# A change to a kernel

A Trainium2 kernel in raw Bass. Each change is traced through the code before it is run; then its result is given, and at the end why.

## The inputs

From the reference program:

~~~python
kernel_name = 'mk_prb_d2_jaxref_r8_7497d0'
~~~

The reference program's inputs, by name, type and shape:

~~~text
L0_attn_x: float32 [1, 2048, 128]
L0_attn_wq: float32 [1024, 128]
L0_attn_w_kv_down: float32 [64, 128]
L0_attn_w_k_up: float32 [1024, 64]
L0_attn_w_v_up: float32 [1024, 64]
L0_attn_wo: float32 [128, 1024]
L0_ffn_weight: float32 [128, 128]
L0_ffn_ln_gamma: float32 [128]
L0_ffn_ln_beta: float32 [128]
L1_attn_q_weight: float32 [128, 16, 8]
L1_attn_v_weight: float32 [128, 16, 8]
L1_attn_out_w: float32 [128, 128]
L1_attn_out_b: float32 [128]
L1_ffn_cn_w1: float32 [128, 128]
L1_ffn_cn_b1: float32 [128]
L1_ffn_cn_w2: float32 [128, 64]
L1_ffn_cn_b2: float32 [64]
L1_ffn_cn_w3: float32 [64, 32]
L1_ffn_cn_b3: float32 [32]
L1_ffn_cn_w4: float32 [32, 1]
L1_ffn_cn_b4: float32 [1]
L1_ffn_gc_w1: float32 [128, 64]
L1_ffn_gc_b1: float32 [64]
L1_ffn_gc_w2: float32 [64, 32]
L1_ffn_gc_b2: float32 [32]
L1_ffn_gc_w3: float32 [32, 1]
L1_ffn_gc_b3: float32 [1]
L1_ffn_adaptive_range: float32 [1]
~~~

## The kernel

This version passes the check below. Parts that the changes do not touch are left out, as marked.

~~~python
from contextlib import ExitStack
import concourse.bass as bass
from concourse import mybir
F32 = mybir.dt.float32
BF16 = mybir.dt.bfloat16
F16 = mybir.dt.float16
I32 = mybir.dt.int32
ALU = mybir.AluOpType
ACT = mybir.ActivationFunctionType
AX = mybir.AxisListType
P = 128
S = 2048
D = 128
H = 16
HD = 64
L = 64
PAIRS = H // 2
CH = 512
NCH = S // CH
NT = S // P
UNITS = sum((4 * c + 4) // 2 for c in range(NCH))
LAG = 3
# ... lines 23 to 28 stand in the diff
SUM_SCALE = 32.0
TWIST_SIGNS = (1.0, -1.0, -1.0, 1.0)
NEG = -1.0e30
LN_EPS, FFN_EPS, EPS, QB = 1e-5, 1e-3, 1e-5, 128.0
CYCLES = 3
UNIT = [(c, k) for c in range(NCH) for k in range(0, 4 * c + 4, 2)]
CHUNK_END = {u: c for u, (c, k) in enumerate(UNIT) if k == 4 * c + 2}
PIECES = [(t, k, min(CH, (t + 1) * P - k)) for t in range(NT) for k in range(0, (t + 1) * P, CH)]
# ... lines 37 to 47 stand in the diff
        e, p = divmod((w + AHEAD) * PER_SLOT, MAXES)
        return [(e, p + j) for j in range(PER_SLOT)] if e < 2 or more else []
    first, second, last = [], [], []
    for e, p in pieces(w - 1):
        if p in CHUNK_MAXED:
# ... lines 53 to 60 stand in the diff
            (last if kind == "sum" else first).append((kind, CHUNK_END[u], e))
    return first, second, last
def plan(slots, first, more):
    n, uses = first, {}
    for w in slots:
        uses[w] = []
        for place in works_of_slot(w, more):
            uses[w].append([(*use, n + j) for j, use in enumerate(place)])
            n += len(place)
# ... lines 70 to 76 stand in the diff
def pool_units(g):
    return g // SLOTS * len(POOL_UNITS) + sum(p < g % SLOTS for p in POOL_UNITS)
BODY = plan(range(START, SLOTS + START), 0, True)
LAST = plan(range(START, SLOTS + START), 0, False)
BEFORE = len(PROLOGUE) + len(in_order(plan(range(START), 0, True)))
FIRST = (len(in_order(BODY)) - BEFORE) % WORK_BANKS
PEELED = plan(range(START), FIRST + len(PROLOGUE), True)
FFN_AFTER = (13, 15, 17, 19)
# ... lines 85 to 91 stand in the diff
        def ps(name, shape):
            return ctx.enter_context(nc.psum_tensor(name, shape, F32))
        def sem(name):
            return ctx.enter_context(nc.semaphore(name))
        ST = ps("ST", [P, 3, CH])
        WK = ps("WK", [P, WORK_BANKS, CH])
        OU = ps("OU", [P, CH])
        RS = ps("RS", [P, CH])
        X = sb("X", [P, NT, D])
# ... lines 101 to 103 left out
        XH = sb("XH", [P, S], F16)
        XL = sb("XL", [P, S], F16)
        LT = sb("LT", [P, S], F16)
# ... lines 107 to 116 stand in the diff
        CO = sb("CO", [P, cols.shape[1]])
        RW = sb("RW", [1, rows.shape[1]])
        QS = sb("QS", [P, 2, S], F16)
        QM = sb("QM", [HD + 1, 2, S], F16)
        KK = sb("KK", [P, 2, S], F16)
        KL = sb("KL", [HD + 1, 2, S], F16)
        SG = sb("SG", [P, 4, S], F16)
        PR = sb("PR", [P, PBUF, 2, CH])
        PL = sb("PL", [P, PBUF, 2, CH], F16)
        SUMS = sb("SUMS", [P, 2, 2, CH])
        SUMH = sb("SUMH", [P, 2, 2, CH], F16)
# ... lines 128 to 138 left out
        AM = sb("AM", [P, 6])
        AMG = sb("AMG", [P, 6])
        EX = sb("EX", [P, 6])
        IV = sb("IV", [P, 6])
        SC = sb("SC", [P, 8])
# ... lines 144 to 146 left out
        IDH = sb("IDH", [P, P], F16)
        MK = sb("MK", [P, 2, P], BF16)
        SEL = sb("SEL", [P, 1])
        SELB = sb("SELB", [P, 1], BF16)
        EPSC = sb("EPSC", [P, 2])
# ... lines 152 to 159 stand in the diff
        ZT = XNT
# ... lines 161 to 166 stand in the diff
        S0 = XN[:, :, :].rearrange("p (c t) d -> p c (t d)", c=NCH)
        H3 = PR[:, 2, 1, :]
        TH = PL[:, :, :, :].bitcast(F32).rearrange("p b j n -> p b (j n)")
        B4 = (ST[:, 0, :], ST[:, 1, :], ST[:, 2, :], WK[:, 2, :])
# ... lines 171 to 174 left out
        NB = (WK[:, 0, :], WK[:, 1, :], OU[:, :], RS[:, :])
# ... lines 176 to 181 left out
        x_in, w_in, m_in = sem("x_in"), sem("w_in"), sem("m_in")
        t_in, g_in = sem("t_in"), sem("g_in")
        dve = sem("dve_chain")
        pool = sem("pool_chain")
        var_ready, std_ready = sem("var_ready"), sem("std_ready")
        xn_ready, xnt_ready, xt_copied = sem("xn_ready"), sem("xnt_ready"), sem("xt_copied")
        split_ready, am_ready, amg_ready = sem("split_ready"), sem("am_ready"), sem("amg_ready")
        iv_ready, wd_ready, w0_high, w0_ready = sem("iv_ready"), sem("wd_ready"), sem("w0_high"), sem("w0_ready")
        latt_ready, latt_high, latt_used = sem("latt_ready"), sem("latt_high"), sem("latt_used")
        lats_ready, lats_high, lats_used = sem("lats_ready"), sem("lats_high"), sem("lats_used")
        gg_ready, gg_scale, gg_high, gg_used = sem("gg_ready"), sem("gg_scale"), sem("gg_high"), sem("gg_used")
        w_scaled, w_high, w_low = sem("w_scaled"), sem("w_high"), sem("w_low")
        const_ready, kl_ready = sem("const_ready"), sem("kl_ready")
        rd2_ready, z_scaled = sem("rd2_ready"), sem("z_scaled")
        z_ready, zt_ready, zt_copied = sem("z_ready"), sem("zt_ready"), sem("zt_copied")
        zmax_ready, zmaxg_ready, wf_ready = sem("zmax_ready"), sem("zmaxg_ready"), sem("wf_ready")
        ffn_ready = sem("ffn_ready")
# ... lines 199 to 204 stand in the diff
        piece_done, mneg_ready, mparts_ready = sem("piece_done"), sem("mneg_ready"), sem("mparts_ready")
        mt_copied, mrow_stacked = sem("mt_copied"), [sem("mrow_stacked0"), sem("mrow_stacked1")]
        scores_ready, probs_ready = sem("scores_ready"), sem("probs_ready")
        low_probs, low_probs_pool = sem("low_probs"), sem("low_probs_pool")
        ou_copied, rs_copied, sums_high, sums_low = sem("ou_copied"), sem("rs_copied"), sem("sums_high"), sem("sums_low")
        unit_summed = sem("unit_summed")
        rl_ready, acc_ready = sem("rl_ready"), sem("acc_ready")
        x1_stats, x1_std, x1n, x1t, x1t_copied = (sem("x1_stats"), sem("x1_std"), sem("x1n"), sem("x1t"),
                                                  sem("x1t_copied"))
        m1_ready, m1_copied = sem("m1_ready"), sem("m1_copied")
        gc_mm, gc_act, gc_done = sem("gc_mm"), sem("gc_act"), sem("gc_done")
        layer1, layer2, layer3, layer4 = sem("layer1"), sem("layer2"), sem("layer3"), sem("layer4")
        h1_ready, h2_ready, h3_ready, th_ready = sem("h1_ready"), sem("h2_ready"), sem("h3_ready"), sem("th_ready")
        s0_ready = sem("s0_ready")
# ... lines 219 to 224 stand in the diff
            return (2 * (w % SLOTS) + j - 2 * START) % (2 * SLOTS) % 3
        def bank_read(kind, a, e, i):
            if kind == "rope":
                return rope_copied, i * ROPES + a + 1
            if kind == "max":
                return piece_done, i * (2 * MAXES) + e * MAXES + a + 1
            chunks = i * (2 * NCH) + e * NCH + a
            if kind == "mrow":
                return mt_copied, chunks + 1
            return (rl_ready, chunks + 1) if kind == "sum" else (acc_ready, chunks + NCH + 1)
        @block.sync
        def _(sp):
            sp.dma_start(X[:, :, :], x.rearrange("(t p) d -> p t d", p=P)).then_inc(x_in, 16)
# ... lines 238 to 248 stand in the diff
                sp.dma_start(WV[:, :, half, :], wv.rearrange("(h d) l -> d h l", d=HD)).then_inc(g_in, 16)
            sp.dma_start(WO[:, :, :], woT.rearrange("(h d) m -> d h m", d=HD)).then_inc(g_in, 16)
            def stack_q(slot, i, pair_):
                n = pair_ * (2 * NCH)
                q0 = slot * HD
                sp.wait_ge(high_ready, i * (2 * NCH) + (n + NCH))
                sp.wait_ge(low_ready, i * (2 * NCH) + (n + NCH))
                if pair_:
                    sp.wait_ge(scores_ready, 2 * (i * SLOTS + (slot + 1) * UNITS))
                sp.dma_start(QS[0:HD, slot, :], SG[q0:q0 + HD, 0, :]).then_inc(stacked[slot], 16)
                sp.dma_start(QS[HD:P, slot, :], SG[q0:q0 + HD, 1, :]).then_inc(stacked[slot], 16)
            def stack_k(slot, i, pair_):
                n, q0 = pair_ * (2 * NCH), slot * HD
                sp.wait_ge(high_ready, i * (2 * NCH) + (n + 2 * NCH))
                sp.dma_start(KK[0:HD, slot, :], SG[q0:q0 + HD, 2, :]).then_inc(stacked[slot], 16)
                sp.dma_start(KK[HD:P, slot, :], SG[q0:q0 + HD, 2, :]).then_inc(stacked[slot], 16)
                sp.dma_start(QM[0:HD, slot, :], SG[q0:q0 + HD, 0, :]).then_inc(stacked_low[slot], 16)
                sp.wait_ge(low_ready, i * (2 * NCH) + (n + 2 * NCH))
                sp.dma_start(KL[0:HD, slot, :], SG[q0:q0 + HD, 3, :]).then_inc(stacked_low[slot], 16)
            def mrow(i, e, c):
                sp.wait_ge(mt_copied, i * (2 * NCH) + e * NCH + c + 1)
                sp.dma_start(QM[HD:HD + 1, e % 2, c * CH:(c + 1) * CH], MT[:, c % 2, :]).then_inc(mrow_stacked[c % 2], 16)
            for slot in range(2):
                stack_q(slot, 0, 0)
                stack_k(slot, 0, 0)
# ... lines 274 to 283 stand in the diff
                    stack_k(0, i, 1)
                for e, c in ((1, 3),) + (((2, 0), (2, 1)) if more else ()):
                    mrow(i, e, c)
                if more:
# ... lines 288 to 290 left out
            with sp.Fori(0, PAIRS - 1) as i:
                pair(i, True)
            pair(PAIRS - 1, False)
            for n in range(CYCLES * NCH):
                c = n % NCH
                cs = slice(c * CH, (c + 1) * CH)
                if n < NCH:
                    sp.wait_ge(x1t_copied, c + 1)
                else:
                    sp.wait_ge(cn_out, n - NCH + 1)
# ... lines 301 to 304 left out
            for c in range(NCH):
                sp.wait_ge(y_done, c + 1)
                sp.dma_start(out.rearrange("(t p) d -> p t d", p=P)[:, 4 * c:4 * c + 4, :],
                             X[:, 4 * c:4 * c + 4, :]).then_inc(stored, 16)
            sp.wait_ge(stored, 16 * NCH)
        @block.tensor
        def _(pe):
# ... lines 312 to 353 left out
            def ffn(c):
# ... lines 355 to 358 left out
                    pe.wait_ge(acc_ready, c - 1)
                for t in range(4):
                    mm = pe.matmul(FFN_BANKS[c][:, t * P:(t + 1) * P],
# ... lines 362 to 373 stand in the diff
                    mm = pe.matmul(bank, w(WQL), XH[:, cs], start=False, stop=True)
                else:
                    pe.matmul(bank, w(WKH), LT[:, cs], start=True, stop=False)
                    mm = pe.matmul(bank, w(WKL), LT[:, cs], start=False, stop=True)
                mm.then_inc(rope_ready, 1)
            def max_piece(p, n, slot):
                t, k, w = PIECES[p]
                bank = WK[:, bank_of(n), 0:w]
# ... lines 382 to 384 left out
                if diagonal:
                    mm = pe.matmul(WK[:, bank_of(n), w - P:w], IDB[:, :], MK[:, 0, :], start=False, stop=True)
# ... lines 387 to 429 left out
            def sums(e, c, n):
                rows_ = HD if c == 0 else P
                for t in range(4):
                    for part in (SUMH, SUML):
                        mm = pe.matmul(WK[:, bank_of(n), t:t + 1], part[0:rows_, c % 2, 1, t * P:(t + 1) * P],
                                       SELB[0:rows_, :], start=part is SUMH, stop=part is SUML, skip_group_check=True)
                mm.then_inc(sum_ready, 1)
            def outs(e, c, n, i):
                at = bass.ds(i * (2 * D) + e * D, D) if not isinstance(i, int) else slice((2 * i + e) * D, (2 * i + e + 1) * D)
                for t in range(4):
                    o, ts = WK[:, bank_of(n), t * P:(t + 1) * P], slice(t * P, (t + 1) * P)
# ... lines 441 to 444 left out
            def pair(i, slots, more, before=None):
                units = i * SLOTS
# ... lines 447 to 453 stand in the diff
                        pe.wait_ge(piece_done, i * (2 * MAXES) + PIECES_BEFORE)
                        pe.wait_ge(mt_copied, i * (2 * NCH) + ROWS_BEFORE)
                    else:
                        was, b, f = used[-WORK_BANKS][:3]
# ... lines 458 to 464 stand in the diff
                        if a == 0:
                            pe.wait_ge(stacked[e % 2], i * 64 + 64 * (e // 2 + 1))
                        max_piece(a, n, e % 2)
                    elif kind == "sum":
# ... lines 469 to 472 left out
                for w, (first, second, last) in slots.items():
                    g = w + LAG
                    made = g < SLOTS or more
                    for use in first:
                        work(*use)
# ... lines 478 to 496 left out
                    for use in last:
                        work(*use)
            pe.wait_ge(const_ready, 1)
            for n, (kind, a) in enumerate(PROLOGUE):
                if n >= WORK_BANKS:
                    was, b = PROLOGUE[n - WORK_BANKS]
                    pe.wait_ge({"rope": rope_product, "max": piece_done, "mrow": mt_copied}[was], b + 1)
                if kind == "rope":
                    if n == 0:
                        pe.wait_ge(w0_ready, 2)
# ... lines 507 to 519 stand in the diff
                    if a == 0:
                        pe.wait_ge(stacked[0], 64)
                    max_piece(a, n + FIRST, 0)
                    if a in FFN_AFTER:
                        ffn(FFN_AFTER.index(a))
# ... lines 525 to 542 left out
            pe.wait_ge(ou_copied, H * NCH)
            pe.wait_ge(rs_copied, H * NCH)
            pe.wait_ge(probs_ready, 2 * H * UNITS)
            pe.wait_ge(acc_ready, H * NCH + NCH)
            def layer_1(n):
                cs = slice(n % NCH * CH, (n % NCH + 1) * CH)
# ... lines 549 to 631 left out
        def _(v):
# ... lines 633 to 646 left out
            for t in range(NT):
                last = v.bn_stats(ST6[:, t, :], X[:, t, :])
# ... lines 649 to 654 left out
            for t in range(NT):
                v.tensor_scalar(XN[:, t, :], X[:, t, :], MV[:, t, 0:1], RD[:, t:t + 1],
                                ALU.subtract, ALU.mult).then_inc(xn_ready, 1)
            link(v.tensor_tensor(RD2[:, :], MV[:, :, 1], RD[:, :], ALU.mult))
# ... lines 659 to 667 stand in the diff
            v.tensor_copy(IDH[:, :], mat(IDENT))
            v.tensor_copy(MK[:, 0, :], mat(MASK_QK))
            v.tensor_copy(MK[:, 1, :], mat(MASK_KQ)).then_inc(const_ready, 1)
            def powers_of_two(a, b):
# ... lines 672 to 674 left out
                return v.reciprocal(IV[:, a:b], EX[:, a:b])
# ... lines 676 to 678 left out
            v.tensor_scalar(WT[:, 0:P], mat(WD2), IV[:, 1:2], None, ALU.mult).then_inc(wd_ready, 1)
            v.wait_ge(m1_ready, 1)
            v.tensor_tensor(M1[:, 0, :], RS[:, 0:D], mat(BLK), ALU.mult).then_inc(m1_copied, 1)
            for c in range(NCH):
                cs = slice(c * CH, (c + 1) * CH)
                v.wait_ge(xt_copied, c + 1)
# ... lines 685 to 692 stand in the diff
                v.tensor_tensor(LT[L:P, cs], B4[c][L:P, :], LT[L:P, cs], ALU.subtract).then_inc(latt_used, 1)
            v.wait_ge(m1_ready, 2)
            v.tensor_copy(M1[:, 1, :], RS[:, 0:D]).then_inc(m1_copied, 1)
            link(v.tensor_scalar(SC[:, 1:2], EX[:, 0:1], EX[:, 1:2], HD ** -0.5, ALU.mult, ALU.mult))
            v.tensor_scalar(SC[:, 0:1], SC[:, 1:2], EX[:, 2:3], None, ALU.mult)
            def z_part_1():
                v.wait_ge(zt_copied, NCH)
                v.tensor_reduce(AM[:, 0:1], ZT[:, :], AX.X, ALU.max, apply_absolute_value=True)\
                    .then_inc(zmax_ready, 1)
            def z_part_2():
                v.wait_ge(zmaxg_ready, 1)
                link(v.reciprocal(SC[:, 2:3], AMG[:, 0:1]))
                link(v.tensor_scalar(SC[:, 2:3], SC[:, 2:3], QB, None, ALU.mult))
                link(v.tensor_scalar(ZT[:, :], ZT[:, :], SC[:, 2:3], QB - EPS, ALU.mult, ALU.min))
                v.tensor_scalar(ZT[:, :], ZT[:, :], EPS - QB, None, ALU.max).then_inc(z_ready, 1)
            def other_weights():
# ... lines 709 to 711 left out
                v.tensor_reduce(AM[:, 5:6], mat(W_FFN), AX.X, ALU.add, apply_absolute_value=True).then_inc(am_ready, 1)
            def scales():
                v.wait_ge(amg_ready, 3)
                link(powers_of_two(3, 5))
                v.tensor_scalar(SC[:, 6:7], IV[:, 3:4], IV[:, 4:5], None, ALU.mult).then_inc(gg_scale, 1)
# ... lines 717 to 724 left out
                v.tensor_scalar(WT[:, P:2 * P], WT[:, P:2 * P], -12582912.0, None, ALU.add).then_inc(wf_ready, 1)
                link(v.tensor_scalar(SC[:, 5:6], AMG[:, 0:1], SC[:, 3:4], 1.0 / QB, ALU.mult, ALU.mult))
            def gg_lows():
                for q in range(4):
                    at = slice(q * CH, (q + 1) * CH)
                    v.wait_ge(gg_high, q + 1)
                    v.scalar_tensor_tensor(out=GGL[:, at], in0=GG_BANKS[q], scalar=SC[:, 6:7], in1=GGH[:, at],
                                           op0=ALU.mult, op1=ALU.subtract).then_inc(gg_used, 1)
            def add_ffn(c):
                if c == 0:
                    v.wait_ge(low_ready, 2 * NCH)
                v.wait_ge(ffn_ready, c + 1)
                v.scalar_tensor_tensor(out=ACC[:, 4 * c:4 * c + 4, :].rearrange("p t d -> p (t d)"),
                                       in0=FFN_BANKS[c], scalar=SC[:, 5:6],
                                       in1=X[:, 4 * c:4 * c + 4, :].rearrange("p t d -> p (t d)"),
                                       op0=ALU.mult, op1=ALU.add).then_inc(acc_ready, 1)
# ... lines 741 to 747 left out
            def mneg(c, i, e):
# ... lines 749 to 758 left out
                v.tensor_scalar(MM[:, c % 2, :], best, -1.0 / MSHIFT, None, ALU.mult).then_inc(mparts_ready, 1)
            def mrow_copy(c, n, chunks):
                v.wait_ge(mrow_ready, chunks + 1)
                v.tensor_copy(MT[:, c % 2, :], WK[:, bank_of(n), :].bitcast(F16)[0:4, 0:P]).then_inc(mt_copied, 1)
            def low_of(g, units):
# ... lines 764 to 766 left out
                if k0 < 4 * c:
                    last = v.tensor_tensor(PL[:, b, :, :], PR[:, b, :, :], PH[:, b, :, :], ALU.subtract)
                else:
                    for j in range(2):
                        n0 = (k0 + j - 4 * c) * P
                        last = v.tensor_tensor(PL[:, b, j, n0:CH], PR[:, b, j, n0:CH], PH[:, b, j, n0:CH],
                                               ALU.subtract)
                last.then_inc(low_probs, 1)
            def recip(c, n, chunks):
                v.wait_ge(sum_ready, chunks + 1)
                v.reciprocal(RL[:, c % 2, :], WK[:, bank_of(n), 0:4]).then_inc(rl_ready, 1)
            def add_out(c, n, chunks):
# ... lines 779 to 781 left out
                for t in range(4):
                    a = ACC[:, 4 * c + t, :]
                    last = v.scalar_tensor_tensor(out=a, in0=WK[:, bank_of(n), t * P:(t + 1) * P],
# ... lines 785 to 805 left out
            def stats(c):
                v.wait_ge(acc_ready, (H - 1) * NCH + c + 1 + NCH)
# ... lines 808 to 813 left out
            def pair(i, slots, more):
                for w, (first, second, last) in slots.items():
# ... lines 816 to 820 left out
                    for kind, c, e, _ in first:
                        if kind == "out" and e == 1 and not more and c < NCH - 1:
                            stats(c)
            for n, (kind, a) in enumerate(PROLOGUE, FIRST):
                if kind == "rope":
                    k, c, swapped = a // 2, a // 2 % NCH, a % 2
                    v.wait_ge(rope_ready, a + 1)
                    if k >= 2 and swapped == 0:
                        v.wait_ge(low_ready, k - 1)
                    v.tensor_tensor(RB0[:, k % 2, swapped, :], WK[:, bank_of(n), :],
                                    (COS, SIN)[swapped][:, c * CH:(c + 1) * CH], ALU.mult)\
                        .then_inc(rope_product, 1)
                    if swapped:
                        v.wait_ge(rope_product, a + 1)
                        v.tensor_tensor(RB0[:, k % 2, 0, :], RB0[:, k % 2, 0, :], RB0[:, k % 2, 1, :], ALU.add)\
                            .then_inc(rope_summed, 1)
# ... lines 837 to 843 stand in the diff
                        for g in range(2):
                            v.wait_ge(lats_high, g + 1)
                            v.tensor_tensor(LS[:, 8 * g:8 * g + 8, 1, :],
                                            LATS_BANKS[g][:, :].rearrange("p (t l) -> p t l", l=L),
                                            LS[:, 8 * g:8 * g + 8, 0, :], ALU.subtract).then_inc(lats_used, 1)
                elif kind == "max":
# ... lines 850 to 854 left out
                    if a - 2 in FFN_AFTER:
                        add_ffn(FFN_AFTER.index(a - 2))
# ... lines 857 to 868 left out
            for t in range(NT):
                v.tensor_scalar(XN[:, t, :], ACC[:, t, :], MV[:, t, 0:1], RD[:, t:t + 1],
                                ALU.subtract, ALU.mult).then_inc(x1n, 1)
# ... lines 872 to 878 left out
            v.tensor_scalar(TC[:, 4:5], TC[:, 9:10], 1.0 / S, None, ALU.mult).then_inc(gc_done, 1)
# ... lines 880 to 884 left out
            for cyc in range(CYCLES):
                for c in range(NCH):
                    cs = slice(c * CH, (c + 1) * CH)
# ... lines 888 to 895 left out
                for c in range(NCH):
                    cs = slice(c * CH, (c + 1) * CH)
                    v.wait_ge(th_ready, cyc * NCH + c + 1)
                    prod = v.tensor_tensor(TH[:, c, :], TH[:, c, :], TW[:, cs], ALU.mult)
                    if cyc < CYCLES - 1:
                        link(prod)
                        v.tensor_tensor(COS[:, cs], S0[:, c, :], TH[:, c, :], ALU.add).then_inc(cn_out, 1)
                    else:
                        prod.then_inc(cn_out, 1)
            for c in range(NCH):
                v.wait_ge(y_ready, c + 1)
                v.tensor_tensor(X[:, 4 * c:4 * c + 4, :].rearrange("p t d -> p (t d)"),
                                ACC[:, 4 * c:4 * c + 4, :].rearrange("p t d -> p (t d)"),
                                B4[c], ALU.add).then_inc(y_done, 1)
        @block.scalar
        def _(act):
# ... lines 912 to 915 left out
            for c in range(NCH):
                act.wait_ge(xnt_ready, c + 1)
                act.activation(XNT[:, c * CH:(c + 1) * CH], B4[c], ACT.Copy)
# ... lines 919 to 925 stand in the diff
            def high(k, n, rb=RB):
                kind, c = divmod(k, NCH)
                act.wait_ge(rope_summed, n + 1)
                act.activation(SG[:, 2 * kind, c * CH:(c + 1) * CH], rb[:, k % 2, 0, :], ACT.Copy).then_inc(high_ready, 1)
            def probs(g, units):
                c, k0 = UNIT[g % UNITS]
                act.wait_ge(unit_summed, units + g + 1)
                for j in range(2):
                    n0 = max(0, k0 + j - 4 * c) * P
                    act.wait_ge(scores_ready, 2 * (units + g) + j + 1)
                    act.activation(PR[:, g % PBUF, j, n0:CH], ST[:, scores_bank(g - LAG, j), n0:CH], ACT.Exp,
                                   scale=SC[:, 0:1]).then_inc(probs_ready, 1)
            def copy_chunk(e, c, w, i):
                act.wait_ge(unit_summed, i * SLOTS + PBUF + w + 1)
                if not isinstance(i, int) or i > 0 or c >= 2:
                    act.wait_ge(acc_ready, i * (2 * NCH) + e * NCH + c - 1 + NCH)
                n = i * (2 * NCH) + e * NCH + c + 1
                act.activation(SUMS[:, c % 2, 0, :], OU[:, :], ACT.Copy, scale=1.0 / SUM_SCALE).then_inc(ou_copied, 1)
                act.activation(SUMS[:, c % 2, 1, :], RS[:, :], ACT.Copy).then_inc(rs_copied, 1)
# ... lines 945 to 957 stand in the diff
                                act.wait_ge(stacked[slot], i * 64 + 64)
                                act.wait_ge(stacked_low[slot], i * 32 + 32)
                        high(k, i * (2 * NCH) + 2 * NCH + k)
                    for kind, a, e, n in second:
                        if kind == "rope":
                            rope_copy(a, n, i)
                    if w + LAG < SLOTS or more:
                        probs(w + LAG, i * SLOTS)
                    e, u = divmod(w, UNITS)
                    if u in CHUNK_END and (w < SLOTS or more):
                        copy_chunk(e, CHUNK_END[u], w, i)
            for k in range(2 * NCH):
                high(k, k, RB0)
                if k == NCH:
                    for g in range(2):
                        act.wait_ge(lats_ready, g + 1)
                        act.activation(LS[:, 8 * g:8 * g + 8, 0, :],
                                       LATS_BANKS[g][:, :].rearrange("p (t l) -> p t l", l=L), ACT.Copy)\
                            .then_inc(lats_high, 1)
            act.wait_ge(split_ready, NCH)
            for c in range(NCH):
                act.wait_ge(zt_ready, c + 1)
                act.activation(ZT[:, c * CH:(c + 1) * CH], ZT_BANKS[c], ACT.Identity, bias=CO[:, BETA:BETA + 1],
# ... lines 981 to 993 stand in the diff
            with act.Fori(0, PAIRS - 1) as i:
                pair(i, BODY, True)
            pair(PAIRS - 1, LAST, False)
# ... lines 997 to 999 left out
            for c in range(NCH):
                act.wait_ge(x1t, c + 1)
                act.activation(XNT[:, c * CH:(c + 1) * CH], B4[c], ACT.Copy)\
# ... lines 1003 to 1005 left out
            for cyc in range(CYCLES):
# ... lines 1007 to 1026 left out
                for c in range(NCH):
# ... lines 1028 to 1030 left out
                    act.activation(TH[:, c, :], NB[c], ACT.Tanh, bias=TC[:, 10:11], scale=0.5).then_inc(th_ready, 1)
        @block.gpsimd
        def _(pool):
            pool.memset(KL[HD:HD + 1, :, :], MSHIFT).then_inc(kl_ready, 1)
            pool.wait_ge(kl_ready, 1)
            pool.wait_ge(am_ready, 1)
            pool.partition_all_reduce(AMG[:, 0:3], AM[:, 0:3], P, bass.bass_isa.ReduceOp.max).then_inc(amg_ready, 1)
# ... lines 1038 to 1040 left out
            for t in range(NT):
                last = pool.tensor_scalar(Z[:, t, :], XN[:, t, :], RD2[:, t:t + 1], None, ALU.mult)
            last.then_inc(z_scaled, 1)
            def rotated(k):
                kind, c = divmod(k, NCH)
                return 2 * kind, slice(c * CH, (c + 1) * CH)
            def add(k, n):
                pool.wait_ge(rope_product, n * 2 + 2)
                pool.tensor_tensor(RB[:, k % 2, 0, :], RB[:, k % 2, 0, :], RB[:, k % 2, 1, :], ALU.add).then_inc(rope_summed, 1)
            def low(k, n, rb=RB):
                part, cs = rotated(k)
                pool.wait_ge(high_ready, n + 1)
                pool.tensor_tensor(SG[:, part + 1, cs], rb[:, k % 2, 0, :], SG[:, part, cs], ALU.subtract)\
                    .then_inc(low_ready, 1)
            for k in range(2 * NCH):
# ... lines 1056 to 1062 stand in the diff
            pool.partition_all_reduce(AMG[:, 3:5], AM[:, 3:5], P, bass.bass_isa.ReduceOp.max).then_inc(amg_ready, 1)
            pool.partition_all_reduce(AMG[:, 5:6], AM[:, 5:6], P, bass.bass_isa.ReduceOp.add).then_inc(amg_ready, 1)
            pool.wait_ge(amg_ready, 3)
            scale_weights(0)
            pool.wait_ge(w_scaled, 1)
            pool.wait_ge(zmax_ready, 1)
            pool.partition_all_reduce(AMG[:, 0:1], AM[:, 0:1], P, bass.bass_isa.ReduceOp.max)\
                .then_inc(zmaxg_ready, 1)
# ... lines 1071 to 1080 stand in the diff
                pool.wait_ge(probs_ready, 2 * (units + g + 1))
                pool.tensor_tensor(PL[:, g % PBUF, :, :], PR[:, g % PBUF, :, :], PH[:, g % PBUF, :, :], ALU.subtract)\
                    .then_inc(low_probs_pool, 1)
            def pair(i, slots, more):
                for w, (first, second, last) in slots.items():
                    if (w + 2 < SLOTS or more) and (w + 2) % SLOTS in POOL_UNITS:
                        low_of(w + 2, i * SLOTS)
                    e, u = divmod(w - 1, UNITS)
                    if u in CHUNK_END and w > 0 and (w - 1 < SLOTS or more):
                        c = CHUNK_END[u]
# ... lines 1091 to 1111 stand in the diff
            pair(PAIRS - 1, LAST, False)
def causal(transposed):
    import numpy as np
    m = np.triu(np.full((P, P), NEG, np.float32), 1)
    return m.T if transposed else m
def rotary():
    import numpy as np
    inv = (1.0 / np.float32(10000.0) ** (np.arange(0, HD, 2, dtype=np.float32) / np.float32(HD))).astype(np.float32)
    ang = (np.arange(S, dtype=np.float32)[None, :] * inv[:, None]).astype(np.float64)
    cos, sin = np.cos(ang).astype(np.float32), np.sin(ang).astype(np.float32)
    return np.concatenate([cos] * 4), np.concatenate([-sin, sin] * 2)
def kernel(**inputs):
    import numpy as np
    import concourse.bacc as bacc
# ... lines 1126 to 1133 stand in the diff
        full[:a.shape[0], :a.shape[1]] = a
        return full
    q1, v1 = (g[f"L1_attn_{n}_weight"].reshape(D, D) for n in "qv")
    wd = g["L0_attn_w_kv_down"].T
    blocks = np.kron(np.eye(H, dtype=np.float32), np.full((D // H, D // H), (D // H) ** -0.5, np.float32))
    c, z = "L1_ffn_cn_", "L1_ffn_gc_"
    mats = [np.eye(P, dtype=np.float32), np.concatenate([wd, wd], 1), g["L0_ffn_weight"],
            causal(False), causal(True),
            q1, q1.T, v1, g["L1_attn_out_w"].T, blocks,
            g[c + "w1"], g[c + "w2"], np.concatenate([g[c + "w3"]] * 2), np.broadcast_to(np.concatenate([g[c + "w4"]] * 4), (P, P)),
            g[z + "w1"], g[z + "w2"], np.broadcast_to(g[z + "w3"], (32, P))]
    vecs = [g[c + "b1"], np.tile(g[c + "b2"], 2), np.tile(g[c + "b3"], 4), np.broadcast_to(g[c + "b4"], (P,)),
            g[z + "b1"], g[z + "b2"], np.broadcast_to(g[z + "b3"], (P,)),
            np.broadcast_to(g["L1_ffn_adaptive_range"], (P,)), np.repeat(TWIST_SIGNS, P // 4),
            g["L0_ffn_ln_gamma"], g["L0_ffn_ln_beta"]]
    cols = np.zeros((P, len(vecs)), np.float32)
    for n, vec in enumerate(vecs):
        cols[:vec.size, n] = vec
# ... lines 1152 to 1158 stand in the diff
    nc = bacc.Bacc("TRN2", target_bir_lowering=False, num_devices=1)
    arrays = {k: np.ascontiguousarray(a) for k, a in arrays.items()}
    args = {k: nc.dram_tensor(k, a.shape, mb.dt.from_np(a.dtype), kind="ExternalInput").ap()
            for k, a in arrays.items()}
    args["out"] = nc.dram_tensor("out", (S, D), F32, kind="ExternalOutput").ap()
    build(nc, **args)
    r = run(nc, [arrays], core_ids=[0])
    return np.asarray(r.results[0]["out"]).reshape(1, S, D)
~~~

## The check

Each version is built for the chip and then run in the instruction-level simulator with its race detector on. The run must end, and the outputs must be finite and agree with the reference within bounds. A version can fail by a data race, a semaphore race, a deadlock, NaN or inf, wrong values, a read of memory that it has not written, or a refusal by the build. The simulator fills memory that was never written with NaN and refuses most reads of bytes that still belong to an earlier tile. The race detector takes semaphore waits and drains, with what follows from them, as order. Queue order serves between TensorE's matmuls and transposes, except in the row-tile case below; on another engine it does not order a compute instruction's write after an earlier compute instruction's read, whatever the distance. It also counts as data races, when nothing orders them, two engines on one PSUM bank and 32-partition quadrant, reads included; two matmuls from different row tiles of one tiling mode into one bank and quadrant; and two Pool instructions in which different Q7 cores both read or both write the same 16 partitions, the cores being counted from each operand's start partition. A wait on an engine's compute instruction covers its earlier compute instructions. Most reads of SBUF or PSUM bytes last written under another tensor's name are refused, padding included.

## Change 1, to the kernel above

~~~diff
--- before.py
+++ after.py
@@ -23,6 +23,7 @@
 WORK_BANKS = 3
 POOL_UNITS = (26, 28, 32, 34, 36)
 HIGH_LAG = 3
+WCOLS = (PAIRS + 1) * P
 PBUF = 4
 RA_BUFS = 4
 MSHIFT = 2048.0
@@ -37,11 +38,11 @@
 MAXES = len(PIECES)
 PER_SLOT = 2
 AHEAD = 13
-ROPES = 4 * NCH
-ROPE_FIRST = 5
+ROPES = 2 * NCH
 SUM_LAG, OUT_LAG = 3, 4
 SLOTS = 2 * UNITS
 START = 5
+ROPE_SLOTS = tuple(START + 3 * k // 2 for k in range(ROPES))
 CHUNK_MAXED = {max(p for p, (t, _, _) in enumerate(PIECES) if t // 4 == c): c for c in range(NCH)}
 def works_of_slot(w, more):
     def pieces(w):
@@ -53,8 +54,8 @@
             first.append(("mrow", CHUNK_MAXED[p], e))
     for (e, p), place in zip(pieces(w), (first, second)):
         place.append(("max", p, e))
-    if more and 0 <= w - ROPE_FIRST < ROPES:
-        second.append(("rope", w - ROPE_FIRST, 2))
+    if more and w in ROPE_SLOTS:
+        second.append(("rope", ROPE_SLOTS.index(w), 2))
     for lag, kind in ((SUM_LAG, "sum"), (OUT_LAG, "out")):
         e, u = divmod(w - lag, UNITS)
         if e >= 0 and (e < 2 or more) and u in CHUNK_END:
@@ -70,7 +71,7 @@
     return uses
 def in_order(uses):
     return [use for w in uses for place in uses[w] for use in place]
-PROLOGUE = [("rope", r) for r in range(ROPES)]
+PROLOGUE = [("rope", r) for r in range(2 * ROPES)]
 for _p in range(AHEAD * PER_SLOT):
     PROLOGUE += [("max", _p)] + ([("mrow", CHUNK_MAXED[_p])] if _p in CHUNK_MAXED else [])
 POOL_LOWS = [{g - UNITS * e for g in POOL_UNITS if g // UNITS == e} for e in range(2)]
@@ -85,7 +86,7 @@
 SCORES_AFTER = 21
 PIECES_BEFORE = (START + AHEAD) * PER_SLOT
 ROWS_BEFORE = sum(kind == "mrow" for kind, *_ in PROLOGUE + in_order(PEELED))
-def build(nc, x, wqT, wqpT, wkT, wkpT, wv, woT, mats, cols, rows, cosT, sinT, out):
+def build(nc, x, wqT, wkT, wv, woT, mats, cols, rows, cosT, sinT, out):
     with ExitStack() as ctx:
         def sb(name, shape, dt=F32):
             return ctx.enter_context(nc.sbuf_tensor(name, shape, dt))
@@ -107,10 +108,10 @@
         LS = sb("LS", [P, NT, 2, L], F16)
         COS = sb("COS", [P, S])
         SIN = sb("SIN", [P, S])
-        WQH = sb("WQH", [P, 2, H * HD], F16)
-        WQL = sb("WQL", [P, 2, H * HD], F16)
-        WKH = sb("WKH", [P, 2, H * HD], F16)
-        WKL = sb("WKL", [P, 2, H * HD], F16)
+        WQH = sb("WQH", [P, WCOLS], F16)
+        WQL = sb("WQL", [P, WCOLS], F16)
+        WKH = sb("WKH", [P, WCOLS], F16)
+        WKL = sb("WKL", [P, WCOLS], F16)
         GGH = sb("GGH", [P, H * D], F16)
         GGL = sb("GGL", [P, H * D], BF16)
         MA = sb("MA", [P, mats.shape[1]])
@@ -152,8 +153,8 @@
         WT = sb("WT", [P, 2 * D])
         M1 = sb("M1", [P, 2, D])
         RAW = PR[:, :, :, :].rearrange("p b j n -> p (b j n)")
-        WQ = RAW[:, 0:2 * H * HD].rearrange("p (a n) -> p a n", a=2)
-        WKU = RAW[:, 2 * H * HD:4 * H * HD].rearrange("p (a n) -> p a n", a=2)
+        WQ = RAW[:, 0:WCOLS]
+        WKU = RAW[:, WCOLS:2 * WCOLS]
         WV = SUMS[0:HD, :, :, :].rearrange("p b s n -> p (b s n)").rearrange("p (h a l) -> p h a l", h=H, a=2)
         WO = PL[0:HD, :, :, :].bitcast(F32).rearrange("p b j n -> p (b j n)").rearrange("p (h m) -> p h m", h=H)
         Z = XN
@@ -161,6 +162,7 @@
         RA = XN[:, :, :].rearrange("p (b t) d -> p b (t d)", b=RA_BUFS)
         RB = XNT[:, :].rearrange("p (b j n) -> p b j n", b=2, j=2)
         RB0 = ACC[:, :, :].rearrange("p (b j t) d -> p b j (t d)", b=2, j=2)
+        RSW = X[:, :, :].rearrange("p (b t) d -> p b (t d)", b=RA_BUFS)
         TW = SG[:, 0:2, :].bitcast(F32).rearrange("p a n -> p (a n)")
         H1 = PR[:, :, 0, :]
         H2 = PR[:, 0:2, 1, :]
@@ -199,6 +201,7 @@
         rope_ready, max_ready, mrow_ready = sem("rope_ready"), sem("max_ready"), sem("mrow_ready")
         sum_ready, out_ready = sem("sum_ready"), sem("out_ready")
         rope_copied, rope_product, rope_summed = sem("rope_copied"), sem("rope_product"), sem("rope_summed")
+        halves_swapped = [sem(f"halves_swapped{b}") for b in range(RA_BUFS)]
         high_ready, low_ready = sem("high_ready"), sem("low_ready")
         stacked = [sem("slot0_stacked"), sem("slot1_stacked")]
         stacked_low = [sem("slot0_low_stacked"), sem("slot1_low_stacked")]
@@ -219,6 +222,8 @@
         swapped_in, cn_out = [sem(f"swapped_in{c}") for c in range(NCH)], sem("cn_out")
         y_ready, y_done, stored = sem("y_ready"), sem("y_done"), sem("stored")
         block = ctx.enter_context(nc.Block())
+        def first_blocks(w):
+            return w[:, :].rearrange("p (b n) -> p b n", n=P)[:, ::PAIRS, :]
         def bank_of(n):
             return n % WORK_BANKS
         def scores_bank(w, j):
@@ -238,11 +243,9 @@
             sp.dma_start(MA[:, :], mats).then_inc(m_in, 16)
             sp.dma_start(CO[:, :], cols).then_inc(m_in, 16)
             sp.dma_start(RW[:, :], rows).then_inc(m_in, 16)
-            sp.dma_start(WQ[:, 0, :], wqT).then_inc(w_in, 16)
-            sp.dma_start(WQ[:, 1, :], wqpT).then_inc(w_in, 16)
+            sp.dma_start(WQ[:, :], wqT).then_inc(w_in, 16)
             for half in range(2):
-                sp.dma_start(WKU[half * L:half * L + L, 0, :], wkT).then_inc(w_in, 16)
-                sp.dma_start(WKU[half * L:half * L + L, 1, :], wkpT).then_inc(w_in, 16)
+                sp.dma_start(WKU[half * L:half * L + L, :], wkT).then_inc(w_in, 16)
             sp.dma_start(COS[:, :], cosT).then_inc(t_in, 16)
             sp.dma_start(SIN[:, :], sinT).then_inc(t_in, 16)
             for half in range(2):
@@ -274,10 +277,20 @@
             mrow(0, 0, 0)
             mrow(0, 0, 1)
             mrow(0, 0, 2)
+            def swap(i, k):
+                sp.wait_ge(rope_copied, i * ROPES + k + 1)
+                b = k % RA_BUFS
+                for q in range(4):
+                    to, of = q * (HD // 2), (q ^ 1) * (HD // 2)
+                    sp.dma_start(RSW[to:to + HD // 2, b, :], RA[of:of + HD // 2, b, :]).then_inc(halves_swapped[b], 16)
             def pair(i, more):
-                for e, c in ((0, 3), (1, 0), (1, 1)):
+                for (e, c), swaps in (((0, 3), (0, 1)), ((1, 0), (2, 3)), ((1, 1), (4, 5))):
+                    for k in swaps if more else ():
+                        swap(i, k)
                     mrow(i, e, c)
                 if more:
+                    swap(i, 6)
+                    swap(i, 7)
                     stack_q(0, i, 1)
                 mrow(i, 1, 2)
                 if more:
@@ -362,12 +375,11 @@
                                    ZT[:, (4 * c + t) * P:(4 * c + t + 1) * P], WT[:, P:2 * P],
                                    start=True, stop=True, skip_group_check=True)
                 mm.then_inc(ffn_ready, 1)
-            def rope(r, n, pair_):
-                kind, c, swapped = r // (2 * NCH), r // 2 % NCH, r % 2
+            def rope(kind, c, n, block_):
                 bank = WK[:, bank_of(n), :]
                 cs = slice(c * CH, (c + 1) * CH)
                 def w(t):
-                    return t[:, swapped, 0:P] if isinstance(pair_, int) and pair_ == 0 else t[:, swapped, bass.ds(pair_ * P, P)]
+                    return t[:, block_ * P:block_ * P + P] if isinstance(block_, int) else t[:, bass.ds(block_ * P, P)]
                 if kind == 0:
                     pe.matmul(bank, w(WQH), XH[:, cs], start=True, stop=False)
                     pe.matmul(bank, w(WQH), XL[:, cs], start=False, stop=False)
@@ -447,7 +459,7 @@
                 used = list(before or [])
                 def work(kind, a, e, n):
                     if len(used) < WORK_BANKS:
-                        was = in_order(BODY)[len(used) - WORK_BANKS:][0]
+                        was = [use for use in in_order(BODY) if bank_of(use[3]) == bank_of(n)][-1]
                         assert was[0] == "max" or was[:2] == ("sum", 0)
                         if was[0] == "sum":
                             pe.wait_ge(rl_ready, i * (2 * NCH) + 1)
@@ -458,7 +470,7 @@
                         pe.wait_ge(*((rope_product, b + 1) if f is None else bank_read(was, b, f, i)))
                     used.append((kind, a, e))
                     if kind == "rope":
-                        rope(a, n, i + 1)
+                        rope(a // NCH, a % NCH, n, i + 1)
                     elif kind == "mrow":
                         mrow(a, n, i * (2 * NCH) + e * NCH + a)
                     elif kind == "max":
@@ -507,13 +519,13 @@
                     if bank_of(n + FIRST) == 2:
                         pe.wait_ge(latt_used, NCH)
                     pe.wait_ge(split_ready, a // 2 % NCH + 1)
-                    rope(a, n + FIRST, 0)
+                    rope(a // (2 * NCH), a // 2 % NCH, n + FIRST, a % 2 * PAIRS)
                     if a == NCH:
                         pe.wait_ge(m1_copied, 2)
                         pe.matmul(RS[:, 0:D], mat(Q1T), M1[:, 1, :], start=True, stop=True).then_inc(m1_ready, 1)
                     if a == 2 * NCH - 1:
                         latent_by_token()
-                    if a == ROPES - 1:
+                    if a == 2 * ROPES - 1:
                         ffn_transposes()
                         latent_to_model()
                 elif kind == "max":
@@ -659,9 +671,9 @@
             v.tensor_tensor(RD2[:, :], RD2[:, :], RD[:, :], ALU.mult).then_inc(var_ready, 1)
             v.wait_ge(m_in, 48)
             v.tensor_reduce(AM[:, 1:2], mat(WD2), AX.X, ALU.max, apply_absolute_value=True)
-            v.wait_ge(w_in, 96)
-            v.tensor_reduce(AM[:, 0:1], WQ[:, 0, :], AX.X, ALU.max, apply_absolute_value=True)
-            v.tensor_reduce(AM[:, 2:3], WKU[:, 0, :], AX.X, ALU.max, apply_absolute_value=True).then_inc(am_ready, 1)
+            v.wait_ge(w_in, 48)
+            v.tensor_reduce(AM[:, 0:1], WQ[:, :], AX.X, ALU.max, apply_absolute_value=True)
+            v.tensor_reduce(AM[:, 2:3], WKU[:, :], AX.X, ALU.max, apply_absolute_value=True).then_inc(am_ready, 1)
             v.wait_ge(std_ready, 2)
             v.reciprocal(RD2[:, :], SD[:, :]).then_inc(rd2_ready, 1)
             v.tensor_copy(IDB[:, :], mat(IDENT))
@@ -685,8 +697,8 @@
                 v.tensor_tensor(XL[:, cs], XNT[:, cs], XH[:, cs], ALU.subtract).then_inc(split_ready, 1)
             for k, (raw, hi, lo) in enumerate(((WQ, WQH, WQL), (WKU, WKH, WKL))):
                 v.wait_ge(w0_high, k + 1)
-                v.scalar_tensor_tensor(out=lo[:, :, 0:P], in0=raw[:, :, 0:P], scalar=IV[:, 2 * k:2 * k + 1],
-                                       in1=hi[:, :, 0:P], op0=ALU.mult, op1=ALU.subtract).then_inc(w0_ready, 1)
+                v.scalar_tensor_tensor(out=first_blocks(lo), in0=first_blocks(raw), scalar=IV[:, 2 * k:2 * k + 1],
+                                       in1=first_blocks(hi), op0=ALU.mult, op1=ALU.subtract).then_inc(w0_ready, 1)
             for c in range(NCH):
                 cs = slice(c * CH, (c + 1) * CH)
                 v.wait_ge(latt_high, c + 1)
@@ -837,7 +849,7 @@
                     if a == NCH + 1:
                         v.wait_ge(m1_ready, 3)
                         v.tensor_copy(M1[:, 0, :], RS[:, 0:D]).then_inc(m1_copied, 1)
-                    if a == ROPES - 1:
+                    if a == 2 * ROPES - 1:
                         other_weights()
                         z_part_1()
                     if a == 3 * NCH - 1:
@@ -919,7 +931,8 @@
                 act.activation(XH[:, c * CH:(c + 1) * CH], B4[c], ACT.Copy).then_inc(xt_copied, 1)
             act.wait_ge(iv_ready, 1)
             for k, (raw, hi) in enumerate(((WQ, WQH), (WKU, WKH))):
-                act.activation(hi[:, :, 0:P], raw[:, :, 0:P], ACT.Copy, scale=IV[:, 2 * k:2 * k + 1]).then_inc(w0_high, 1)
+                act.activation(first_blocks(hi), first_blocks(raw), ACT.Copy, scale=IV[:, 2 * k:2 * k + 1])\
+                    .then_inc(w0_high, 1)
             for c in range(NCH):
                 act.wait_ge(latt_ready, c + 1)
                 act.activation(LT[:, c * CH:(c + 1) * CH], B4[c], ACT.Copy).then_inc(latt_high, 1)
@@ -945,13 +958,13 @@
                 act.wait_ge(ou_copied, n)
                 act.wait_ge(rs_copied, n)
                 act.activation(SUMH[:, c % 2, :, :], SUMS[:, c % 2, :, :], ACT.Copy).then_inc(sums_high, 1)
-            def rope_copy(r, n, i):
-                act.wait_ge(rope_ready, i * ROPES + ROPES + r + 1)
-                act.wait_ge(rope_product, i * ROPES + ROPES + r - RA_BUFS + 1)
-                act.activation(RA[:, r % RA_BUFS, :], WK[:, bank_of(n), :], ACT.Copy).then_inc(rope_copied, 1)
+            def rope_copy(k, n, i):
+                act.wait_ge(rope_ready, i * ROPES + 2 * ROPES + k + 1)
+                act.wait_ge(rope_product, i * (2 * ROPES) + 2 * ROPES + 2 * (k - RA_BUFS) + 2)
+                act.activation(RA[:, k % RA_BUFS, :], WK[:, bank_of(n), :], ACT.Copy).then_inc(rope_copied, 1)
             def pair(i, slots, more):
                 for w, (first, second, last) in slots.items():
-                    k, odd = divmod(w - ROPE_FIRST - HIGH_LAG, 2)
+                    k, odd = divmod(w - START - HIGH_LAG, 2)
                     if more and not odd and 0 <= k < 2 * NCH:
                         if k == 0:
                             for slot in range(2):
@@ -981,13 +994,12 @@
                                scale=CO[:, GAMMA:GAMMA + 1]).then_inc(zt_copied, 1)
             for k, (raw, hi) in enumerate(((WQ, WQH), (WKU, WKH))):
                 act.wait_ge(w_scaled, k + 1)
-                for j in range(2):
-                    act.activation(hi[:, j, P:H * HD], raw[:, j, P:H * HD], ACT.Copy).then_inc(w_high, 1)
+                act.activation(hi[:, P:H * HD], raw[:, P:H * HD], ACT.Copy).then_inc(w_high, 1)
             act.wait_ge(gg_scale, 1)
             for q in range(4):
                 act.wait_ge(gg_ready, q + 1)
                 act.activation(GGH[:, q * CH:(q + 1) * CH], GG_BANKS[q], ACT.Copy, scale=SC[:, 6:7]).then_inc(gg_high, 1)
-            act.wait_ge(w_low, 4)
+            act.wait_ge(w_low, 2)
             for g in range(LAG):
                 probs(g, 0)
             pair(0, PEELED, True)
@@ -1056,7 +1068,7 @@
                 low(k, k, RB0)
             def scale_weights(k):
                 raw = (WQ, WKU)[k]
-                pool.tensor_scalar(raw[:, :, P:H * HD], raw[:, :, P:H * HD], IV[:, 2 * k:2 * k + 1], None, ALU.mult)\
+                pool.tensor_scalar(raw[:, P:H * HD], raw[:, P:H * HD], IV[:, 2 * k:2 * k + 1], None, ALU.mult)\
                     .then_inc(w_scaled, 1)
             pool.wait_ge(low_ready, 2 * NCH)
             pool.wait_ge(am_ready, 2)
@@ -1071,10 +1083,8 @@
             pool.wait_ge(zmaxg_ready, 1)
             scale_weights(1)
             for k, (raw, hi, lo) in enumerate(((WQ, WQH, WQL), (WKU, WKH, WKL))):
-                for j in range(2):
-                    pool.wait_ge(w_high, 2 * k + j + 1)
-                    pool.tensor_tensor(lo[:, j, P:H * HD], raw[:, j, P:H * HD], hi[:, j, P:H * HD], ALU.subtract)\
-                        .then_inc(w_low, 1)
+                pool.wait_ge(w_high, k + 1)
+                pool.tensor_tensor(lo[:, P:H * HD], raw[:, P:H * HD], hi[:, P:H * HD], ALU.subtract).then_inc(w_low, 1)
             def low_of(g, units):
                 c, k0 = UNIT[g % UNITS]
                 assert k0 < 4 * c
@@ -1091,21 +1101,22 @@
                         pool.wait_ge(sums_high, i * (2 * NCH) + e * NCH + c + 1)
                         pool.tensor_tensor(SUML[:, c % 2, :, :], SUMS[:, c % 2, :, :], SUMH[:, c % 2, :, :],
                                            ALU.subtract).then_inc(sums_low, 1)
-                    for kind, r, e, n in second:
-                        if kind == "rope":
-                            k, j = divmod(r, 2)
-                            part, cs = rotated(k)
-                            m = i * (2 * NCH) + 2 * NCH + k
-                            pool.wait_ge(low_ready, m - 1)
-                            pool.wait_ge(rope_copied, i * ROPES + r + 1)
-                            pool.tensor_tensor(RB[:, k % 2, j, :], RA[:, r % RA_BUFS, :], (COS, SIN)[j][:, cs],
-                                               ALU.mult).then_inc(rope_product, 1)
-                            if j == 1:
-                                add(k, m)
-                                if k:
-                                    low(k - 1, m - 1)
-                            if r == ROPES - 1:
-                                low(k, m)
+                    k, odd = divmod(w - START - 1, 2)
+                    if more and not odd and 0 <= k < ROPES:
+                        m = i * ROPES + ROPES + k
+                        part, cs = rotated(k)
+                        b = k % RA_BUFS
+                        pool.wait_ge(low_ready, m - 1)
+                        pool.wait_ge(rope_copied, i * ROPES + k + 1)
+                        pool.tensor_tensor(RB[:, k % 2, 0, :], RA[:, b, :], COS[:, cs], ALU.mult).then_inc(rope_product, 1)
+                        pool.wait_ge(halves_swapped[b], i * (64 * ROPES // RA_BUFS) + 64 * (k // RA_BUFS) + 64)
+                        pool.tensor_tensor(RB[:, k % 2, 1, :], RSW[:, b, :], SIN[:, cs], ALU.mult)\
+                            .then_inc(rope_product, 1)
+                        add(k, m)
+                        if k:
+                            low(k - 1, m - 1)
+                        if k == ROPES - 1:
+                            low(k, m)
             pair(0, PEELED, True)
             with pool.Fori(0, PAIRS - 1) as i:
                 pair(i, BODY, True)
@@ -1126,8 +1137,9 @@
     from concourse import mybir as mb
     from concourse.bass_utils import run_bass_kernel_spmd as run
     g = {k: np.asarray(v) for k, v in inputs.items()}
-    def swapped(w):
-        return w.reshape(H, 2, HD // 2, -1)[:, ::-1].reshape(H * HD, -1)
+    def with_swapped(w):
+        swapped = w[:P].reshape(2, 2, HD // 2, -1)[:, ::-1].reshape(P, -1)
+        return np.concatenate([w, swapped]).T
     def wide(a):
         a = a if a.ndim == 2 else a[None, :]
         full = np.zeros((P, D), np.float32)
@@ -1152,7 +1164,7 @@
     cos, sin = rotary()
     wq, wk = g["L0_attn_wq"], g["L0_attn_w_k_up"]
     arrays = dict(
-        x=g["L0_attn_x"][0], wqT=wq.T, wqpT=swapped(wq).T, wkT=wk.T, wkpT=swapped(wk).T,
+        x=g["L0_attn_x"][0], wqT=with_swapped(wq), wkT=with_swapped(wk),
         wv=g["L0_attn_w_v_up"], woT=g["L0_attn_wo"].T, mats=np.concatenate([wide(m) for m in mats], 1),
         cols=cols, rows=np.concatenate([g["L1_attn_out_b"], np.ones(P, np.float32)])[None, :],
         cosT=cos, sinT=sin)
~~~

### Trace

**Step 1, the hunks.**
- Constants: `WCOLS` = 9·128 = 1152. `ROPES` goes 16 → 8. `ROPE_SLOTS` = 5,6,8,9,11,12,14,15. The prologue keeps 16 ropes.
- `build` loses `wqpT`, `wkpT`. The four f16 weight tensors shrink from 2048 to 1152 columns, so SBUF use falls. `WQ`, `WKU` become flat slices of `RAW` (PR).
- `RSW` is a new view of X; four new semaphores `halves_swapped`; helper `first_blocks`.
- SP: three weight DMAs (w_in 48), and `swap`, four 32-partition copies RA → RSW.
- PE: `rope` takes a block index; the `was` lookup goes by bank.
- DVE, ACT, Pool: flat weight operands, `w_high`/`w_low` totals 4 → 2, one rope copy per (kind, chunk), Pool reads RSW for the sine product.
- Host: `with_swapped` appends the swapped first 128 rows.

**Step 2, weights.** `with_swapped` gives [1152, d], transposed to [d, 1152]: blocks 0–7 are the pairs, block 8 is pair 0 swapped. Prologue `a % 2 * PAIRS` picks block 0 or 8; a=0..15 gives kind a//8, chunk a//2%4. The body passes `i + 1`, i=0..6, so blocks 1..7, columns 128..1023. `first_blocks` takes `::8` of 9 blocks: 0 and 8. Pool scales only 128..1023, so blocks 0 and 8 stay raw and are scaled by IV in ACT and DVE. `w_in` is 16 + 2·16 = 48. `w_high` waits 1, 2 and `w_low` wait 2 match one increment each. All columns have a writer.

**Step 3, does less of PR being filled expose NaN?** PR has 4096 elements; RAW used to fill all, now 2304. Buffers 0 and 1 (0..2047) are still filled on all 128 partitions, since WKU is loaded in both halves. Those are the buffers that the diagonal units g=0, 1 write only from n0. Buffers 2 and 3 are first written by g=2, 3, units (1,0) and (1,2), where k0+j−4 < 0 gives n0 = 0, the full width. So even a full-width read finds written bytes.

**Step 4, bank rotation.** PIECES has 4·(1+2+3+4) = 40 entries. BODY holds 80 max + 8 mrow + 8 rope + 8 sum + 8 out = 112 uses; 112 mod 3 = 1, whereas the old 120 divided evenly. Can the loop edge reuse an unread bank? Slot 44 ends with max 34, max 35, sum (0, e=2) at n=109, 110, 111: banks 1, 2, 0. The next trip's n=0 is bank 0, whose last user is the sum; the new lookup selects n=111 and waits `rl_ready` ≥ 8i+1, exactly that sum. n=1, 2 follow the two maxes, covered by `piece_done` ≥ 80i+36. The assert holds for all three. From n=3 on, `used[-3]` is the same bank.

Entry for i=0: PROLOGUE = 16+26+3 = 45; PEELED = 10 max + one sum = 11; BEFORE = 56; FIRST = 56 mod 3 = 2. PEELED thus ends on n = 57, bank 0, again the sum. LAST starts at n=0 as well, so the same reasoning covers it.

**Step 5, FIRST changed from 1 to 2.** Rope a=0 now sits in bank 2, which is B4[3]. The line `if bank_of(n + FIRST) == 2: pe.wait_ge(latt_used, NCH)` follows it, so the guard now falls at a=0 rather than a=1. Does that deadlock? DVE's latent loop precedes its rope products and needs nothing from rope 0; no matmul besides rope 0 moved behind the guard. Banks 0 and 1 come later than before in that respect. The definitions of the LATS, GG, ZT and FFN banks are left out.

**Step 6, counters.** rope_ready: 16 + 8i + k + 1, as ACT waits. rope_product: 16 in the prologue, 16 per pair; ACT waits 16i+16+2(k−4)+2. For k=0 that is 16i+10, both products of k=4 of the preceding round, the last users of buffer 0. For k=7, 16i+24, products of k=3. `add` with m = 8i+8+k waits 16i+16+2k+2, right. `low_ready` ≥ m−1 frees RB[k%2] from k−2. rope_copied 8i+k+1 agrees in `swap`, Pool and `bank_read`.

halves_swapped[b]: four DMAs of 16 make 64, two rounds per pair make 128; the wait 128i + 64(k//4) + 64 is the full sum. Can a later swap fill an earlier count? The Trainium skill's DMA page warns of DMAs that share one semaphore. Swap k+4 needs rope_copied of k+4, behind both products of k, the second behind the full 64. The four within a round are awaited only together.

**Step 7, RSW over X.** Last early reader of X: `add_ffn`, run at a=15,17,19,21. First writer: swap(0,0), after rope_copied 1, after rope_ready 17, after PE's first body use waited `piece_done` ≥ 36; that DVE increment lies after the a=21 work, and the wait covers earlier DVE instructions. So the reads are ordered. RA reuse: rope_copy k+4 waits the sine product of k, which waited the DMA that reads RA. The final write of X by DVE follows the attention of the last pair, which came through rope_summed, high and the stacking. Same tensor name throughout.

**Step 8, values.** `to = 32q`, `of = 32(q^1)` exchanges the halves of each 64-row head, the same as the swapped weight rows; SIN carries −sin, sin. The partition starts 0, 32, 64, 96 are in dim 0, which the DMA page requires. The operands of the changed Pool instructions all start at 0.

**Step 9, deadlock on SP.** Copies 0,1 come from ACT slots 5,6; mrow(0,3) from slot 7 (piece 39 is at w=6), needed for g=12 at PE slot 9. Copies 2,3: slots 8,9; mrow(1,0): 9, needed at 17. Copies 4,5: 11,12; mrow(1,1): 13. Copies 6,7: 14,15; then stack_q waits scores 20 units, slot 17. Could a swap be stuck behind an mrow that needs it? Pool handles k at slot 6+2k, ACT's high at 8+2k: high(2) at 12 needs swap 2, behind mrow(0,3) of slot 7. high(6) at 20 needs swap 6, behind mrow(1,1) of slot 13. At slot 20 Pool waits for high(7) of ACT slot 22; Pool's SUML for slot 20 is issued before it, and the first Pool unit, 26, is taken at slot 24. No cycle. PE's slot 9 max after rope 2 waits ACT slot 8, whose high(0) needs only swap 0.

**Step 10, weighing.** No fault was found. The riskiest access is the DMA write of RSW into X, closed by PE's `pe.wait_ge(piece_done, i * (2 * MAXES) + PIECES_BEFORE)`; next is the bank reuse at the loop edge, closed by the new lookup. What remains is left-out bank definitions and the builder's step slice. The forecast is a pass.

Verdict before the run: it passes the check (chance of passing: 88 in 100).

### Result

The version passed the check.

## Why change 1 passed

A near version failed with a data race:

~~~text
PsumBankConflict: PSUM bank conflict (core 0): DVE READ(WK) and the earlier PE WRITE(WK) both use PSUM bank 3, partitions 0-31, and nothing orders them: the earlier instruction is PE instruction #270 and engine DVE is only synchronized with PE instructions through #269.
Prior Instruction I-698 :  PE Matmult wait:S[mt_copied]>=R[PE_tmp_695] out=[dt.float32@WK_set:[[1536, 128], [1, 512]]] in=[dt.float16@KK_set:[[4096, 128], [1, 512]], dt.float16@QS_set+1920:[[4096, 128], [1, 128]]] start_tensor_calc=True stop_tensor_calc=True tile_size=(128, 128) tile_position=(0, 0)  update:S[max_ready]++1
[cut]
~~~

From that version to this one:

~~~diff
--- before.py
+++ after.py
@@ -460,5 +460,5 @@
                 def work(kind, a, e, n):
                     if len(used) < WORK_BANKS:
-                        was = in_order(BODY)[len(used) - WORK_BANKS:][0]
+                        was = [use for use in in_order(BODY) if bank_of(use[3]) == bank_of(n)][-1]
                         assert was[0] == "max" or was[:2] == ("sum", 0)
                         if was[0] == "sum":
~~~

The change cuts `ROPES` from 16 to 8, so one body has 112 bank uses where it had 120. 120 divides by `WORK_BANKS` = 3; 112 leaves 1. The last three uses, n = 109, 110, 111, are max, max and the sum, in banks 1, 2 and 0, and the next trip starts at bank 0. The user that must be finished is therefore the sum, not the use three from the end. The new `[use for use in in_order(BODY) if bank_of(use[3]) == bank_of(n)][-1]` selects it and emits the `rl_ready` wait before n = 0.

The near version kept `in_order(BODY)[len(used) - WORK_BANKS:][0]`, which gives max, max, sum for n = 0, 1, 2: the `rl_ready` wait comes two uses late. Its message fits. The named matmul writes PSUM bank 3, which is WK's bank 0 after the three ST banks. `QS_set+1920` with `KK_set` at offset 0 is piece 36, the first max of slot 5. The DVE read is likely `recip` on the sum; the message names only WK. The rule, that two engines on one bank and quadrant need an order, is in the message and on the Trainium skill's PSUM page.

On a chip. No chip run of this version is shown, and a pass in the simulator leaves that open.

The trace in hindsight. Step 4 decided it; its counts (112, banks 1, 2, 0, FIRST = 2) recount correctly, and the near version's race confirms that edge. Step 10 ranked it second, behind RSW.

Step 5 is false in "Banks 0 and 1 come later than before": with FIRST 1 → 2, bank 1 moves from a=0 to a=2, but bank 0 moves earlier, from a=2 to a=1.

Step 9 is false in "scores 20 units, slot 17": `g = w + LAG` puts the twentieth unit, g=19, at slot 16. The no-cycle argument survives.

Step 5 rested on left-out bank definitions; the pass settles that doubt for the checker, and also steps 6, 7 and 9 on swap counts, X reuse and SP order.

To carry over. When a change alters the number of bank uses in a loop body, take that count modulo the number of banks, and check that the wait at the loop edge names the last user of the same bank rather than the use a fixed distance back.
